# Start-up weight preparation rescheduled: ternary quantisation of the two FFN weights split in two, and the conv2 weights prepared earlier

A Trainium2 kernel in raw Bass, reviewed for correctness before it was run.

## The reference

~~~python
import numpy as np
import jax
import jax.numpy as jnp
def _softmax(x, axis=-1):
    return jax.nn.softmax(x, axis=axis)
def _gelu(x):
    return jax.nn.gelu(x, approximate=True)
def _silu(x):
    return jax.nn.silu(x)
def _sigmoid(x):
    return jax.nn.sigmoid(x)
def _layernorm(x, axis=-1, eps=1e-05):
    m = jnp.mean(x, axis=axis, keepdims=True)
    v = jnp.var(x, axis=axis, keepdims=True)
    return (x - m) / jnp.sqrt(v + eps)
def _scatter_add(tgt, idx, src, axis=0):
    return tgt.at[idx].add(src)
def _segment_sum(src, seg, n):
    return jax.ops.segment_sum(src, seg, n)
kernel_name = 'mk_early_fusion_d1_tok_img1024_r4_e7c503'
def setup_inputs(seed: int=0):
    np.random.seed(seed)
    _w = jnp.asarray
    def _rec_inputs():
        import jax
        import jax.numpy as jnp
        _rk = jax.random.key(seed)
        x = -0.000356955 + 1 * jax.random.normal(jax.random.fold_in(_rk, 1), (32, 3, 224, 224), jnp.float32)
        txt = 0.000100671 + 0.999662 * jax.random.normal(jax.random.fold_in(_rk, 2), (32, 128, 256), jnp.float32)
        return (x, txt)
    x, txt = _rec_inputs()
    def _L0_tok_setup():
        import jax, jax.numpy as jnp
        import numpy as np
        EMBED_DIM = 256
        PATCH = 14
        GRID = 16
        PATCH_DIM = 3 * PATCH * PATCH
        key = jax.random.key(seed)
        k1, k2, k3 = jax.random.split(key, 3)
        x = jax.random.normal(k1, (128, 3, 224, 224), dtype=jnp.float32)
        W = jax.random.normal(k2, (EMBED_DIM, PATCH_DIM), dtype=jnp.float32) * (1.0 / np.sqrt(PATCH_DIM))
        b = jax.random.normal(k3, (EMBED_DIM,), dtype=jnp.float32) * 0.01
        return {'x': x, 'W': W, 'b': b}
    _L0_tok_all = _L0_tok_setup()
    _L0_tok_in = {k: v for k, v in _L0_tok_all.items() if k in ('W', 'b')}
    del _L0_tok_all
    def _L0_attn_setup():
        import jax, jax.numpy as jnp
        import numpy as np
        DIM = 256
        HEADS = 16
        HIDDEN = 512
        EPS = 1e-06
        def _rmsnorm(x, scale):
            norm = jnp.linalg.norm(x, axis=-1, keepdims=True)
            return x * (scale * (x.shape[-1] ** 0.5 + EPS) / norm)
        key = jax.random.key(seed)
        ks = jax.random.split(key, 8)
        B, N, C = (4, 1024, DIM)
        s = 0.02
        return {'x': jax.random.normal(ks[0], (B, N, C), dtype=jnp.float32), 'scale1': jnp.ones((C,), jnp.float32), 'scale2': jnp.ones((C,), jnp.float32), 'gamma': jnp.ones((C,), jnp.float32), 'qkv_w': jax.random.normal(ks[1], (3 * C, C), jnp.float32) * s, 'proj_w': jax.random.normal(ks[2], (C, C), jnp.float32) * s, 'proj_b': jnp.zeros((C,), jnp.float32), 'conv1_w': jax.random.normal(ks[3], (HIDDEN, C), jnp.float32) * s, 'conv1_b': jnp.zeros((HIDDEN,), jnp.float32), 'conv2_w': jax.random.normal(ks[4], (C, HIDDEN), jnp.float32) * s, 'conv2_b': jnp.zeros((C,), jnp.float32)}
    _L0_attn_all = _L0_attn_setup()
    _L0_attn_in = {k: v for k, v in _L0_attn_all.items() if k in ('scale1', 'scale2', 'gamma', 'qkv_w', 'proj_w', 'proj_b', 'conv1_w', 'conv1_b', 'conv2_w', 'conv2_b')}
    del _L0_attn_all
    def _L0_ffn_setup():
        import jax, jax.numpy as jnp
        import numpy as np
        EPS = 1e-06
        LN_EPS = 1e-05
        def _absmean_core(W):
            gamma = jnp.mean(jnp.abs(W)) + EPS
            Ws = W / gamma
            Wq = jnp.sign(Ws) * jnp.minimum(jnp.round(jnp.abs(Ws)), 1.0)
            return (Wq, gamma)
        @jax.custom_vjp
        def absmean(W):
            return _absmean_core(W)[0]
        def _absmean_fwd(W):
            Wq, gamma = _absmean_core(W)
            return (Wq, gamma)
        def _absmean_bwd(gamma, g):
            return (g / gamma,)
        absmean.defvjp(_absmean_fwd, _absmean_bwd)
        def layernorm(x, w, b, eps=LN_EPS):
            mu = jnp.mean(x, axis=-1, keepdims=True)
            var = jnp.mean((x - mu) ** 2, axis=-1, keepdims=True)
            return (x - mu) * jax.lax.rsqrt(var + eps) * w + b
        key = jax.random.key(seed)
        k1, k2, k3 = jax.random.split(key, 3)
        d, h = (256, 1024)
        B, T = (8, 512)
        return {'x': jax.random.normal(k1, (B, T, d), jnp.float32), 'W_fc': jax.random.normal(k2, (h, d), jnp.float32), 'ln_w': jnp.ones((h,), jnp.float32), 'ln_b': jnp.zeros((h,), jnp.float32), 'W_proj': jax.random.normal(k3, (d, h), jnp.float32)}
    _L0_ffn_all = _L0_ffn_setup()
    _L0_ffn_in = {k: v for k, v in _L0_ffn_all.items() if k in ('W_fc', 'ln_w', 'ln_b', 'W_proj')}
    del _L0_ffn_all
    return {'x': x, 'txt': txt, 'L0_tok_W': _L0_tok_in['W'], 'L0_tok_b': _L0_tok_in['b'], 'L0_attn_scale1': _L0_attn_in['scale1'], 'L0_attn_scale2': _L0_attn_in['scale2'], 'L0_attn_gamma': _L0_attn_in['gamma'], 'L0_attn_qkv_w': _L0_attn_in['qkv_w'], 'L0_attn_proj_w': _L0_attn_in['proj_w'], 'L0_attn_proj_b': _L0_attn_in['proj_b'], 'L0_attn_conv1_w': _L0_attn_in['conv1_w'], 'L0_attn_conv1_b': _L0_attn_in['conv1_b'], 'L0_attn_conv2_w': _L0_attn_in['conv2_w'], 'L0_attn_conv2_b': _L0_attn_in['conv2_b'], 'L0_ffn_W_fc': _L0_ffn_in['W_fc'], 'L0_ffn_ln_w': _L0_ffn_in['ln_w'], 'L0_ffn_ln_b': _L0_ffn_in['ln_b'], 'L0_ffn_W_proj': _L0_ffn_in['W_proj']}
def reference(x, txt, L0_tok_W, L0_tok_b, L0_attn_scale1, L0_attn_scale2, L0_attn_gamma, L0_attn_qkv_w, L0_attn_proj_w, L0_attn_proj_b, L0_attn_conv1_w, L0_attn_conv1_b, L0_attn_conv2_w, L0_attn_conv2_b, L0_ffn_W_fc, L0_ffn_ln_w, L0_ffn_ln_b, L0_ffn_W_proj):
    import jax
    import jax.numpy as jnp
    def _L0_tok_ref(x, W, b):
        import jax, jax.numpy as jnp
        import numpy as np
        EMBED_DIM = 256
        PATCH = 14
        GRID = 16
        PATCH_DIM = 3 * PATCH * PATCH
        B, C, H, Wd = x.shape
        patches = x.reshape(B, C, GRID, PATCH, GRID, PATCH)
        patches = patches.transpose(0, 2, 4, 1, 3, 5)
        patches = patches.reshape(B, GRID * GRID, PATCH_DIM)
        return jnp.einsum('bpk,ek->bpe', patches, W) + b
    def _L0_attn_ref(x, scale1, scale2, gamma, qkv_w, proj_w, proj_b, conv1_w, conv1_b, conv2_w, conv2_b):
        import jax, jax.numpy as jnp
        import numpy as np
        DIM = 256
        HEADS = 16
        HIDDEN = 512
        EPS = 1e-06
        def _rmsnorm(x, scale):
            norm = jnp.linalg.norm(x, axis=-1, keepdims=True)
            return x * (scale * (x.shape[-1] ** 0.5 + EPS) / norm)
        B, N, C = x.shape
        h, d = (HEADS, C // HEADS)
        xn = _rmsnorm(x, scale1)
        qkv = jnp.einsum('bnc,fc->bnf', xn, qkv_w)
        qkv = qkv.reshape(B, N, 3, h, d).transpose(2, 0, 3, 1, 4)
        q, k, v = (qkv[0], qkv[1], qkv[2])
        phi = lambda t: jnp.exp(-0.5 * t * t)
        q, k = (phi(q), phi(k))
        kv = jnp.einsum('bhnd,bhne->bhde', k, v)
        z = 1.0 / (jnp.einsum('bhnd,bhd->bhn', q, k.sum(2)) + 1e-06)
        out = jnp.einsum('bhnd,bhde,bhn->bhne', q, kv, z)
        out = out.transpose(0, 2, 1, 3).reshape(B, N, C)
        attn = jnp.einsum('bnc,oc->bno', out, proj_w) + proj_b
        x = x + gamma * attn
        xn2 = _rmsnorm(x, scale2)
        hdd = jax.nn.gelu(jnp.einsum('bnc,hc->bnh', xn2, conv1_w) + conv1_b, approximate=False)
        mlp = jnp.einsum('bnh,ch->bnc', hdd, conv2_w) + conv2_b
        return x + gamma * mlp
    def _L0_ffn_ref(x, W_fc, ln_w, ln_b, W_proj):
        import jax, jax.numpy as jnp
        import numpy as np
        EPS = 1e-06
        LN_EPS = 1e-05
        def _absmean_core(W):
            gamma = jnp.mean(jnp.abs(W)) + EPS
            Ws = W / gamma
            Wq = jnp.sign(Ws) * jnp.minimum(jnp.round(jnp.abs(Ws)), 1.0)
            return (Wq, gamma)
        @jax.custom_vjp
        def absmean(W):
            return _absmean_core(W)[0]
        def _absmean_fwd(W):
            Wq, gamma = _absmean_core(W)
            return (Wq, gamma)
        def _absmean_bwd(gamma, g):
            return (g / gamma,)
        absmean.defvjp(_absmean_fwd, _absmean_bwd)
        def layernorm(x, w, b, eps=LN_EPS):
            mu = jnp.mean(x, axis=-1, keepdims=True)
            var = jnp.mean((x - mu) ** 2, axis=-1, keepdims=True)
            return (x - mu) * jax.lax.rsqrt(var + eps) * w + b
        h = jnp.einsum('btd,hd->bth', x, absmean(W_fc))
        h = jax.nn.gelu(h, approximate=False)
        h = layernorm(h, ln_w, ln_b)
        return jnp.einsum('bth,dh->btd', h, absmean(W_proj))
    h = _L0_tok_ref(x, L0_tok_W, L0_tok_b)
    h = jnp.concatenate([h, txt], axis=1)
    h = h + _L0_attn_ref(_layernorm(h, axis=-1), L0_attn_scale1, L0_attn_scale2, L0_attn_gamma, L0_attn_qkv_w, L0_attn_proj_w, L0_attn_proj_b, L0_attn_conv1_w, L0_attn_conv1_b, L0_attn_conv2_w, L0_attn_conv2_b)
    h = h + _L0_ffn_ref(_layernorm(h, axis=-1), L0_ffn_W_fc, L0_ffn_ln_w, L0_ffn_ln_b, L0_ffn_W_proj)
    return h
_drawn_inputs = setup_inputs
def setup_inputs(seed=0):
    import zlib
    import numpy as np
    out = dict(_drawn_inputs(seed))
    spreads = {'L0_attn_scale1': (1.0, 0.6),
     'L0_attn_scale2': (1.0, 0.6),
     'L0_attn_gamma': (1.0, 0.6),
     'L0_attn_proj_b': (0.0, 0.1),
     'L0_attn_conv1_b': (0.0, 0.535),
     'L0_attn_conv2_b': (0.0, 0.1),
     'L0_ffn_ln_w': (1.0, 0.2),
     'L0_ffn_ln_b': (0.0, 0.1)}
    factors = {'L0_tok_b': 5.374, 'L0_attn_qkv_w': 8.0, 'L0_attn_proj_w': 8.0}
    for name, (base, spread) in spreads.items():
        noise = np.random.default_rng([zlib.crc32(name.encode()), seed]).standard_normal(out[name].shape)
        drawn = base * np.exp(spread * noise) if base else spread * noise
        out[name] = jnp.asarray(drawn.astype(out[name].dtype))
    for name, factor in factors.items():
        out[name] = (out[name] * factor).astype(out[name].dtype)
    return out
~~~

## The kernel before

This version passed the check below.

Parts that the change does not touch are left out, as marked.

~~~python
import numpy as np
from contextlib import ExitStack
import concourse.bass as bass
from concourse import mybir
P = 128
BATCHES = 32
GRID, PATCH, CHANNELS = 16, 14, 3
PATCHES = GRID * GRID
PIXELS = CHANNELS * PATCH * PATCH
TEXT = 128
TOKENS = PATCHES + TEXT
TILES = TOKENS // P
IMAGE_TILES = PATCHES // P
DIM = 256
GROUPS = DIM // P
HEADS, HEAD = 16, 16
GROUP_HEADS = P // HEAD
HIDDEN = 512
HIDDEN_TILES = HIDDEN // P
WIDE = 1024
WIDE_TILES = WIDE // P
PAIRS = WIDE_TILES // 2
FULL = PIXELS // P
REST = PIXELS - FULL * P
LN_EPS = 1e-5
RMS_EPS = 1e-6
WEIGHT_SCALE = 64.0
KV_SCALE = 1.0 / 64
Q_SCALE = 16384.0
OUT_SCALE = 8.0
GELU_SCALE = 16.0
ATTN_SCALE = OUT_SCALE * WEIGHT_SCALE
MLP_SCALE = GELU_SCALE * WEIGHT_SCALE
SQUARE_SCALE = 1.0 / 16
RMS_FACTOR = (DIM ** 0.5 + RMS_EPS) / DIM ** 0.5
DEN_EPS = 1e-6 * Q_SCALE * KV_SCALE
FIRST_LOOPED, LAST_LOOPED = 6, 29
def build(nc, image, text, tok_w, tok_b, columns, rows, qkv_w, proj_w, conv1_w, conv2_w, fc_w,
          ffn_w, out):
    fp32, fp16, bf16 = mybir.dt.float32, mybir.dt.float16, mybir.dt.bfloat16
    ALU, ACT, AX = mybir.AluOpType, mybir.ActivationFunctionType, mybir.AxisListType
    out_v = out.rearrange("b (t p) e -> b p t e", p=P)
    ctx = ExitStack()
    with ctx:
        def sb(name, shape, dt=fp32):
            return ctx.enter_context(nc.sbuf_tensor(name, shape, dt))
        def sem(name):
            return ctx.enter_context(nc.semaphore(name))
# ... lines 49 to 138 left out
        RAW = GROUPS * WIDE
# ... lines 140 to 148 left out
        BANK = 512
        A, B, C, D = (ctx.enter_context(nc.psum_tensor(f"pair_{s}", [P, 2 * BANK], fp32)) for s in "ABCD")
# ... lines 151 to 161 left out
        ND = P + GROUP_HEADS
# ... lines 163 to 168 left out
        sums_ps = A[:, TOKENS:TOKENS + 2 * TILES]
        (tok_loaded, columns_loaded, qkv_loaded, rows_loaded, proj_loaded, conv1_loaded, conv2_loaded,
         fc_loaded, ffn_loaded) = (sem(f"{s}_loaded") for s in (
             "tok", "columns", "qkv", "rows", "proj", "conv1", "conv2", "fc", "ffn"))
        setup_done = sem("setup_done")
        ones_row_set = sem("ones_row_set")
        setup_chain = sem("setup_chain")
        pool_chain = sem("pool_chain")
        tok_ready, qkv_ready, ternary_ready, shift_ready = (
            sem(f"{s}_ready") for s in ("tok", "qkv", "ternary", "shift"))
        absolute_summed = sem("absolute_summed")
        wide_ready = sem("wide_ready")
        bias_ready = sem("bias_ready")
        absolute_taken = sem("absolute_taken")
        compared = sem("compared")
        pe_absolute, pe_shift = sem("pe_absolute"), sem("pe_shift")
        pixels_loaded = [sem(f"pixels_loaded{p}") for p in range(2)]
        text_loaded = [sem(f"text_loaded{p}") for p in range(2)]
# ... lines 187 to 223 left out
        class Step:
            def __init__(self, pair, parity):
                self.looped = not isinstance(pair, int)
                step = 2 * pair + parity
                self.parity = parity
                self.embed, self.attn, self.mlp, self.ffn, self.finish, self.fetch = (
                    step + d if self.looped or 0 <= step + d < BATCHES else None
                    for d in (1, 0, -1, -2, -3, 2))
                if self.looped:
                    self.pair = pair
                else:
                    self.pair = step // 2
        def run(engine, body, ahead=None):
            for step in range(-1, FIRST_LOOPED):
                if ahead and step in ahead:
                    ahead[step]()
                body(Step(step // 2, step % 2))
            with engine.Fori(FIRST_LOOPED // 2, (LAST_LOOPED + 1) // 2) as pair:
                for parity in range(2):
                    body(Step(pair, parity))
            for step in range(LAST_LOOPED + 1, BATCHES + 3):
                body(Step(step // 2, step % 2))
        block = ctx.enter_context(nc.Block())
        @block.sync
        def _(sp):
# ... lines 249 to 263 left out
            sp.dma_start(tok_raw[REST:REST + 1, FULL, :], tok_b[None, :]).then_inc(tok_loaded, 16)
            for dst, src, loaded in ((cols_all[:, :], columns, columns_loaded), (qkv_raw, by_row(qkv_w), qkv_loaded),
                                     (h[0][:, IMAGE_TILES, :], text[0, :, :], text_loaded[0]),
                                     (conv1_raw, by_row(conv1_w), conv1_loaded),
                                     (rows_all[:, :], rows.to_broadcast([P, 3 * DIM]), rows_loaded),
                                     (proj_raw[:, :, :], by_row(proj_w), proj_loaded)):
                sp.dma_start(dst, src).then_inc(loaded, 16)
            fetch_pixels(1, 1)
            for dst, src, loaded in ((conv2_raw, by_row(conv2_w), conv2_loaded),
                                     (fc_raw.rearrange("p (n f) -> p n f", n=GROUPS), by_row(fc_w), fc_loaded),
                                     (ffn_q32, by_row(ffn_w), ffn_loaded)):
                sp.dma_start(dst, src).then_inc(loaded, 16)
            def body(s):
                if s.embed is not None and (s.looped or s.embed > 0):
                    p = 1 - s.parity
                    reached(sp, dve_hx, s.embed - 1)
                    sp.dma_start(h[p][:, IMAGE_TILES, :], text[s.embed, :, :]).then_inc(text_loaded[p], 16)
                if s.fetch is not None and not (isinstance(s.fetch, int) and s.fetch < 2):
                    reached(sp, act_pixels, s.fetch - 1)
                    reached(sp, dve_pixels, s.fetch - 1)
                    fetch_pixels(s.parity, s.fetch)
                if s.finish is not None:
                    p = 1 - s.parity
                    reached(sp, dve_result, s.finish + 1)
                    sp.dma_start(out_v[s.finish, :, :, :], result[p][:, :, :]).then_inc(stored[p], 16)
            run(sp, body)
            for p in range(2):
                sp.wait_ge(stored[p], 16 * (BATCHES // 2))
        @block.gpsimd
        def _(pool):
            G = nc.gpsimd
# ... lines 295 to 313 left out
            G.tensor_copy(block_mask[:, :, :], head_mask[:, :, None].to_broadcast([P, GROUP_HEADS, HEAD])
                          ).then_inc(setup_done, 1)
            def power(dst, src, n, done):
                return G.tensor_tensor(dst, src, minus_half[:, 0:n], ALU.pow).then_inc(done, 1)
            def body(s):
                def add_pair(src, part, done, ready, j):
# ... lines 320 to 324 left out
                    else:
                        reached(pool, done[j - 1], b + 1)
                        first = part[:, :, :]
                    G.tensor_tensor(part[:, :, :], first, src[:, 2 * j:2 * j + 2, :], ALU.add).then_inc(done[j], 1)
                def add_halves(part, total, parts_done, done):
                    b = s.ffn
                    reached(pool, parts_done[PAIRS - 1], b + 1)
                    G.tensor_tensor(total[:, :], part[:, 0, :], part[:, 1, :], ALU.add).then_inc(done, 1)
                def low_total(n):
                    b = s.ffn
                    reached(pool, act_total_hi[n], b + 1)
                    G.tensor_tensor(total_lo[:, n, :], (g_total, square_total)[n][:, :], total_hi[:, n, :],
                                    ALU.subtract).then_inc(pool_total[n], 1)
                def add_g(j):
                    if j == 1:
# ... lines 340 to 345 left out
                if s.finish is not None:
# ... lines 347 to 350 left out
                    G.tensor_tensor(g_var[:, :], g_square_mean[:, :], g_mean_square[:, :],
                                    ALU.subtract).then_inc(pool_g_var, 1)
                    reached(pool, pool_g_var, b + 1)
                    reached(pool, dve_result, b)
# ... lines 355 to 358 left out
                if s.mlp is not None:
                    b = s.mlp
                    reached(pool, dve_mv2, b + 1)
                    G.tensor_tensor(var2[:, :], mv2[:, :, 1], eps[:, 0:TILES], ALU.add).then_inc(pool_var2, 1)
                    reached(pool, pool_var2, b + 1)
                    reached(pool, dve_hn, b)
# ... lines 365 to 370 left out
                if s.embed is not None:
# ... lines 372 to 374 left out
                    power(rstd1[:, 0:TILES], mv1[:, :, 1], TILES, pool_rstd1)
                    G.tensor_tensor(var1[:, :], mv1[:, :, 1], eps[:, 0:TILES], ALU.add).then_inc(pool_var1, 1)
                    reached(pool, pool_var1, b + 1)
                    power(rstd1[:, TILES:2 * TILES], var1[:, :], TILES, pool_rstd1_eps)
                    reached(pool, pool_rstd1, b + 1)
                    G.tensor_tensor(ratio_part[:, 0:TILES], mv1[:, :, 1], rstd1[:, 0:TILES],
                                    ALU.mult).then_inc(pool_ratio_a, 1)
                    reached(pool, pool_rstd1_eps, b + 1)
                    reached(pool, pool_ratio_a, b + 1)
                    G.tensor_tensor(ratio_part[:, TILES:2 * TILES], ratio_part[:, 0:TILES],
                                    rstd1[:, TILES:2 * TILES], ALU.mult).then_inc(pool_ratio_b, 1)
                    reached(pool, pool_ratio_b, b + 1)
                    reached(pool, dve_x1, b - 1)
                    G.tensor_tensor(ratio[p][:, :], ratio_part[:, TILES:2 * TILES], attn_scale[:, 0:TILES],
                                    ALU.mult).then_inc(pool_ratio, 1)
                if s.ffn is not None:
                    add_square(3)
                if s.attn is not None:
                    b = s.attn
                    reached(pool, act_squares1, b + 1)
                    reached(pool, dve_xn, b)
                    power(rms[:, :], squares1[:, :], TILES, pool_rms)
                if s.ffn is not None:
                    add_halves(square_part, square_total, pool_square_part, pool_square_total)
                    low_total(0)
                    low_total(1)
                if s.mlp is not None:
                    b = s.mlp
                    reached(pool, dve_h2, b + 1)
                    reached(pool, dve_result, b - 1)
                    if not s.looped:
                        pool.wait_ge(shift_ready, 1)
                    G.tensor_tensor(h2s[1 - s.parity][:, :, :], h2[:, :, :],
                                    ln_shift[:, None, :].to_broadcast([P, TILES, DIM]), ALU.add).then_inc(pool_h2s, 1)
                if s.attn is not None:
                    b = s.attn
                    reached(pool, dve_hx, b + 1)
                    reached(pool, dve_h2, b)
                    G.tensor_tensor(hxb[:, :, :], hx[:, :, :], mlp_bias[:, None, :].to_broadcast([P, TILES, DIM]),
                                    ALU.add).then_inc(pool_hxb, 1)
            links = [3]
            def link(ins):
                links[0] += 1
                ins.then_inc(pool_chain, 1)
                pool.wait_ge(pool_chain, links[0])
            def biases():
                pool.wait_ge(rows_loaded, 16)
                G.tensor_tensor(mlp_bias[:, :], conv2_b_all, gamma_all, ALU.mult)
                link(G.tensor_tensor(bias_rest[:, :], proj_b_all, gamma_all, ALU.mult))
                link(G.tensor_tensor(bias_rest[:, :], bias_rest[:, :], attn_scale[:, 0:1].to_broadcast([P, DIM]), ALU.mult))
                for part in range(3):
                    at = slice(32 * part, 32 * part + 1)
                    G.tensor_copy(attn_bias[at, :], bias_rest[at, :]).then_inc(bias_ready, 1)
                    pool.wait_ge(bias_ready, part + 1)
                    if part < 2:
                        link(G.tensor_copy(bias_part[:, :], bias_rest[:, :]))
                        link(G.tensor_tensor(bias_rest[:, :], bias_rest[:, :], bias_part[:, :], ALU.subtract))
            def ternary_weights():
                for which, dst in enumerate((fc_q, ffn_q)):
                    flat = dst[:, :, :].rearrange("p n f -> p (n f)")
                    pool.wait_ge(compared, which + 1)
                    last = G.tensor_tensor(flat, flat, below[which], ALU.subtract)
                last.then_inc(ternary_ready, 1)
            def ahead_of_attention():
                biases()
                ternary_weights()
            run(pool, body, {0: ahead_of_attention})
        @block.vector
        def _(dve):
            V = nc.vector
            links = [0]
            def link(ins):
                links[0] += 1
                ins.then_inc(setup_chain, 1)
                dve.wait_ge(setup_chain, links[0])
            def split(hi, lo, src):
                link(V.tensor_copy(hi, src))
                link(V.tensor_tensor(lo, src, hi, ALU.subtract))
            def split_scaled(hi, lo, raw, scale_cols):
                for i in range(GROUPS):
                    last = V.tensor_scalar(hi[:, i, :], raw[:, i, :], scale_cols[:, i:i + 1], None, ALU.mult)
                link(last)
                for i in range(GROUPS):
                    last = V.scalar_tensor_tensor(lo[:, i, :], raw[:, i, :], scale_cols[:, i:i + 1], hi[:, i, :],
                                                  ALU.mult, ALU.subtract)
                link(last)
            V.memset(pixels[0][64:P, FULL, :], 1.0)
            V.memset(pixels[1][64:P, FULL, :], 1.0)
            V.memset(tok_raw[64:P, FULL, :], 1.0).then_inc(ones_row_set, 1)
            def ternary_for_bias():
                dve.wait_ge(ternary_ready, 1)
                V.tensor_copy(ffn_q32, ffn_q[:, :, :])
                V.tensor_copy(ln_w_wide, ln_w_cols[:, :, None].to_broadcast([P, WIDE_TILES, P]))
                V.tensor_copy(ln_b_wide, ln_b_cols[:, :, None].to_broadcast([P, WIDE_TILES, P])
                              ).then_inc(wide_ready, 1)
            def embedding_weights():
                split_pixels(0, 0)
                dve.wait_ge(tok_loaded, 16 * 3)
                link(V.tensor_scalar(tok_hi[:, :, :], tok_raw[:, :, :], WEIGHT_SCALE, None, ALU.mult))
                link(V.scalar_tensor_tensor(tok_lo[:, :, :], tok_raw[:, :, :], WEIGHT_SCALE, tok_hi[:, :, :],
                                            ALU.mult, ALU.subtract))
                V.memset(spacer[:, :], 0.0).then_inc(tok_ready, 1)
                dve.wait_ge(columns_loaded, 16)
                link(V.tensor_scalar(cols_all[:, 0:2 * GROUPS], cols_all[:, 0:2 * GROUPS], RMS_FACTOR * WEIGHT_SCALE,
                                     None, ALU.mult))
                dve.wait_ge(qkv_loaded, 16)
                split_scaled(qkv_hi, qkv_lo, qkv_raw, scale1_cols)
                V.tensor_copy(spacer[:, :], qkv_lo[:, 0, 0:1]).then_inc(qkv_ready, 1)
                conv1_weights()
            def attention_weights():
                dve.wait_ge(setup_done, 1)
                dve.wait_ge(rows_loaded, 16)
                dve.wait_ge(proj_loaded, 16)
                for i in range(GROUPS):
                    last = V.scalar_tensor_tensor(proj_raw[:, i, :], proj_raw[:, i, :], WEIGHT_SCALE,
                                                  gamma_all, ALU.mult, ALU.mult)
                link(last)
                split(proj_hi[:, :, :], proj_lo[:, :, :], proj_raw[:, :, :])
            def mean_absolute():
                dve.wait_ge(pe_absolute, 1)
                V.tensor_scalar(threshold[:, :, 0], D[:, 0:2], 1.0 / (WIDE * DIM), 1e-6, ALU.mult, ALU.add
                                ).then_inc(absolute_taken, 1)
            def compare_ternary():
                dve.wait_ge(absolute_taken, 1)
                V.tensor_scalar(threshold[:, :, 1], threshold[:, :, 0], 0.5, None, ALU.mult)
                link(V.tensor_scalar(threshold[:, :, 2], threshold[:, :, 0], -0.5, None, ALU.mult))
                for which, (raw, above) in enumerate(((fc_raw, fc_q), (ffn_raw, ffn_q))):
                    V.tensor_scalar(below[which], raw, threshold[:, which, 2:3], None, ALU.is_lt)
                    V.tensor_scalar(above[:, :, :].rearrange("p n f -> p (n f)"), raw, threshold[:, which, 1:2], None,
                                    ALU.is_gt).then_inc(compared, 1)
            def conv1_weights():
                dve.wait_ge(conv1_loaded, 16)
                split_scaled(conv1_hi, conv1_lo, conv1_raw, scale2_cols)
            def conv2_weights():
                dve.wait_ge(conv2_loaded, 16)
                for i in range(HIDDEN_TILES):
                    last = V.scalar_tensor_tensor(conv2_raw[:, i, :], conv2_raw[:, i, :], WEIGHT_SCALE, gamma_all,
                                                  ALU.mult, ALU.mult)
                link(last)
                split(conv2_hi[:, :, :], conv2_lo[:, :, :], conv2_raw)
            def shift():
                dve.wait_ge(pe_shift, 1)
                V.tensor_copy(ln_weight_sum[:, :], D[:, DIM:2 * DIM])
                V.tensor_copy(ln_shift[:, :], D[:, 0:DIM]).then_inc(shift_ready, 1)
            def split_pixels(b, p):
                reached(dve, act_pixels, b + 1)
                reached(dve, pe_tok, b)
                V.tensor_tensor(pixels_lo[:, :, :], pixels[p][:, :, :], pixels_hi[:, :, :],
                                ALU.subtract).then_inc(dve_pixels, 1)
            def body(s):
                def low(dst, ps, hi, b, ready, war, war_count, done):
                    reached(dve, ready, b + 1)
                    reached(dve, war, war_count)
                    V.tensor_tensor(dst, ps, hi, ALU.subtract).then_inc(done, 1)
                def split_g(j):
                    b = s.ffn
# ... lines 531 to 536 left out
                    for n in (2 * j, 2 * j + 1):
                        last = V.scalar_tensor_tensor(gw_lo[:, n, :], g[:, n, :], ln_w_cols[:, n:n + 1], gw_hi[:, n, :],
                                                      ALU.mult, ALU.subtract)
                    last.then_inc(dve_gw[j], 1)
                def means():
# ... lines 542 to 544 left out
                    reached(dve, dve_centred, b)
                    V.tensor_scalar(g_mean[:, :], sums_ps[:, 0:TILES], 1.0 / WIDE, None, ALU.mult)
                    V.tensor_scalar(g_minus_mean[:, :], sums_ps[:, 0:TILES], -1.0 / WIDE, None, ALU.mult)
                    V.tensor_scalar(g_square_mean[:, :], sums_ps[:, TILES:2 * TILES], 1.0 / (WIDE * SQUARE_SCALE ** 2), LN_EPS,
                                    ALU.mult, ALU.add).then_inc(dve_g_means, 1)
                def finish():
                    b, p = s.finish, 1 - s.parity
# ... lines 552 to 554 left out
                    stores = s.pair - 2 if s.parity == 0 else s.pair - 1
                    if s.looped or stores > 0:
                        dve.wait_ge(stored[p], 16 * stores)
                    for t in range(TILES):
                        last = V.scalar_tensor_tensor(result[p][:, t, :], ln_weight_sum[:, :], g_minus_mean[:, t:t + 1],
                                                      product[:, t, :], ALU.mult, ALU.add)
                    last.then_inc(dve_centred, 1)
                    reached(dve, dve_centred, b + 1)
                    reached(dve, pool_g_rstd, b + 1)
                    reached(dve, pool_h2s, b + 1)
                    for t in range(TILES):
                        last = V.scalar_tensor_tensor(result[p][:, t, :], result[p][:, t, :], g_rstd[:, t:t + 1],
                                                      h2s[p][:, t, :], ALU.mult, ALU.add)
                    last.then_inc(dve_result, 1)
                if s.attn is not None:
                    b = s.attn
                    reached(dve, act_k01, b + 1)
                    reached(dve, pe_kv, b)
                    V.tensor_scalar(v[:, 0:2, :, 0:P].rearrange("p t g n -> p (t g) n"),
                                    kv01_ps[:, :, DIM:2 * DIM].rearrange("p t (g n) -> p t g n", g=GROUPS),
                                    1.0 / WEIGHT_SCALE, None, ALU.mult).then_inc(dve_v01, 1)
                    reached(dve, act_k2, b + 1)
                    V.tensor_scalar(v[:, 2, :, 0:P], kv2_ps[:, DIM:2 * DIM].rearrange("p (g n) -> p g n", g=GROUPS),
                                    1.0 / WEIGHT_SCALE, None, ALU.mult).then_inc(dve_v2, 1)
                    if not s.looped and b == 0:
                        conv2_weights()
                        mean_absolute()
                if s.mlp is not None:
                    low(xT_lo[:, :, :], xT_ps, xT_hi[:, :, :], s.mlp, act_xT, pe_hid23, s.mlp, dve_xT)
                if s.ffn is not None:
                    low(hT_lo[:, :, :], hT_ps, hT_hi[:, :, :], s.ffn, act_hT, pe_g[PAIRS - 1], s.ffn, dve_hT)
                if s.finish is not None and s.attn is not None:
                    means()
                    finish()
                if s.attn is not None:
                    b = s.attn
                    reached(dve, act_q, b + 1)
                    reached(dve, pe_read, b)
                    V.tensor_scalar(q_hi[:, :, :], q[:, :, :], Q_SCALE, None, ALU.mult).then_inc(dve_q_hi, 1)
                    reached(dve, dve_q_hi, b + 1)
                    V.scalar_tensor_tensor(q_lo[:, :, :], q[:, :, :], Q_SCALE, q_hi[:, :, :], ALU.mult,
                                           ALU.subtract).then_inc(dve_q, 1)
                if s.mlp is not None:
                    b = s.mlp
                    for at, ready, hi_done, done in ((0, act_hid01, dve_hid01_hi, dve_hid01),
# ... lines 600 to 605 left out
                        V.scalar_tensor_tensor(hid_lo[:, at:at + 2, :], hid[:, at:at + 2, :], GELU_SCALE,
                                               hid_hi[:, at:at + 2, :], ALU.mult, ALU.subtract).then_inc(done, 1)
                if s.attn is not None:
                    b = s.attn
# ... lines 610 to 620 left out
                    reached(dve, dve_kv_hi, b + 1)
                    V.tensor_tensor(kv_lo[:, :, :], kv[:, :, :], kv_hi[:, :, :], ALU.subtract).then_inc(dve_kv, 1)
                if s.finish is not None and s.attn is None:
                    means()
                    if s.ffn is None:
                        finish()
                if s.ffn is not None:
                    split_g(0)
                    split_g(1)
                if s.finish is not None and s.attn is None and s.ffn is not None:
                    finish()
                if s.mlp is not None:
# ... lines 633 to 636 left out
                    V.scalar_tensor_tensor(h2[:, :, :], mlp_ps, 1.0 / MLP_SCALE, hxb[:, :, :], ALU.mult,
                                           ALU.add).then_inc(dve_h2, 1)
                    reached(dve, dve_h2, b + 1)
                    for t in range(TILES):
# ... lines 641 to 647 left out
                if s.attn is not None:
                    b = s.attn
                    reached(dve, pe_read, b + 1)
                    V.tensor_scalar(den[:, :, :, :], read_ps[:, :, :, P:ND], DEN_EPS, 1.0 / OUT_SCALE,
                                    ALU.add, ALU.mult).then_inc(dve_den, 1)
                    reached(dve, dve_den, b + 1)
                    V.reciprocal(z[:, :, :, :], den[:, :, :, :]).then_inc(dve_z, 1)
                    reached(dve, dve_z, b + 1)
                    reached(dve, pe_readT, b)
                    for n in range(GROUPS):
                        last = V.tensor_tensor(
                            read[:, :, n * P:(n + 1) * P].rearrange("p t (a c) -> p t a c", c=HEAD),
                            read_ps[:, n, :, 0:P].rearrange("p t (a c) -> p t a c", c=HEAD),
                            z[:, n, :, :][:, :, :, None].to_broadcast([P, TILES, GROUP_HEADS, HEAD]), ALU.mult)
                    last.then_inc(dve_read, 1)
                    if not s.looped and b == 0:
                        compare_ternary()
                if s.ffn is not None:
                    split_g(2)
                    split_g(3)
                if s.embed is not None:
                    b, p = s.embed, 1 - s.parity
                    reached(dve, act_h, b + 1)
                    dve.wait_ge(text_loaded[p], 16 * (s.pair + 1 if s.parity == 0 else s.pair + 2))
                    for t in range(TILES):
                        last = V.bn_stats(stats1[:, t, :], h[p][:, t, :])
                    last.then_inc(dve_stats1, 1)
                    reached(dve, dve_stats1, b + 1)
                    reached(dve, pool_ratio_a, b)
                    V.memset(spacer[:, :], 0.0)
                    for t in range(TILES):
                        last = V.bn_aggr(mv1[:, t, :], stats1[:, t, :])
# ... lines 680 to 684 left out
                if s.embed is not None:
# ... lines 686 to 688 left out
                    for t in range(TILES):
                        last = V.tensor_scalar(a[p][:, t, :], h[p][:, t, :], mv1[:, t, 0:1], rstd1[:, t:t + 1],
                                               ALU.subtract, ALU.mult)
                    last.then_inc(dve_a, 1)
                if s.attn is not None:
# ... lines 694 to 697 left out
                    for t in range(TILES):
                        last = V.scalar_tensor_tensor(x1[:, t, :], a[p][:, t, :], ratio[p][:, t:t + 1],
                                                      attn_ps[:, t, :], ALU.mult, ALU.add)
                    last.then_inc(dve_x1, 1)
                if s.embed is not None:
                    for c in range(GROUPS):
                        low(aT_lo[:, c, :], aT_ps[:, c, :], aT_hi[:, c, :], s.embed, act_aT[c], pe_q, s.embed, dve_aT[c])
                if s.attn is not None:
# ... lines 706 to 708 left out
                    V.scalar_tensor_tensor(hx[:, :, :], x1[:, :, :], 1.0 / ATTN_SCALE, h[p][:, :, :], ALU.mult,
                                           ALU.add).then_inc(dve_hx, 1)
                if s.mlp is not None:
                    b = s.mlp
                    reached(dve, pool_rstd2, b + 1)
                    reached(dve, pe_hT, b)
                    for t in range(TILES):
                        last = V.tensor_scalar(hn[:, t, :], h2[:, t, :], mv2[:, t, 0:1], rstd2[:, t:t + 1],
                                               ALU.subtract, ALU.mult)
                    last.then_inc(dve_hn, 1)
                if s.attn is not None:
                    b = s.attn
                    reached(dve, pool_rms, b + 1)
                    reached(dve, pe_xT, b)
                    for t in range(TILES):
                        last = V.tensor_scalar(xn[:, t, :], x1[:, t, :], rms[:, t:t + 1], DIM ** 0.5, ALU.mult, ALU.mult)
                    last.then_inc(dve_xn, 1)
            run(dve, body, {-1: embedding_weights, 0: attention_weights, 1: ternary_for_bias, 2: shift})
        @block.scalar
        def _(act):
            S = nc.scalar
            act.wait_ge(setup_done, 1)
            S.activation(unread_exp[:, :], eps[:, 0:1], ACT.Exp).then_inc(act_exp_table, 1)
            def high_pixels(b, p, loaded):
                act.wait_ge(pixels_loaded[p], 32 * loaded)
                reached(act, pe_tok, b)
                S.activation(pixels_hi[:, :, :], pixels[p][:, :, :], ACT.Copy).then_inc(act_pixels, 1)
            def absolute_sums():
                act.wait_ge(fc_loaded, 16)
                act.wait_ge(ffn_loaded, 16)
                for n, raw in enumerate((fc_raw, ffn_raw)):
                    last = S.activation(unread_abs[n], raw, ACT.Abs, accum_out=absolute_sum[:, n:n + 1])
                last.then_inc(absolute_summed, 1)
            def body(s):
                def high(dst, ps, b, ready, war, war_count, done):
                    reached(act, ready, b + 1)
                    reached(act, war, war_count)
                    S.activation(dst, ps, ACT.Copy).then_inc(done, 1)
                def gelu(j):
                    b = s.ffn
# ... lines 749 to 844 left out
            def ahead_of_embedding():
                high_pixels(0, 0, 1)
                act.wait_ge(columns_loaded, 16)
            run(act, body, {-1: ahead_of_embedding, 0: absolute_sums})
        @block.tensor
        def _(pe):
            T = nc.tensor
            def ahead_of_embedding():
                pe.wait_ge(tok_ready, 1)
            def ahead_of_attention():
                pe.wait_ge(qkv_ready, 1)
            def mean_absolute():
                pe.wait_ge(setup_done, 1)
                pe.wait_ge(absolute_summed, 1)
                T.matmul(D[:, 0:2], ones_f[:, :], absolute_sum[:, :], start=True, stop=True).then_inc(pe_absolute, 1)
            def ahead_of_ffn():
                pe.wait_ge(wide_ready, 1)
# ... lines 862 to 868 left out
                last.then_inc(pe_shift, 1)
            def three(dst, pairs, bias=None):
                products = []
                for (s_hi, s_lo), (m_hi, m_lo) in pairs:
                    products += [(s_hi, m_hi), (s_hi, m_lo), (s_lo, m_hi)]
                if bias is not None:
                    products.append((ones_bf[:, :], bias))
                for n, (stationary, mov) in enumerate(products):
                    last = T.matmul(dst, stationary, mov, start=n == 0, stop=n == len(products) - 1)
                return last
            def tile(x, c, t):
                return x[:, c, t * P:(t + 1) * P]
            def turn(ps, src, groups_done=None):
# ... lines 882 to 886 left out
                return last
            def body(s):
                def keys_values(t, ps):
                    return three(ps, [((tile(aT_hi, c, t), tile(aT_lo, c, t)),
                                             (qkv_hi[:, c, DIM:], qkv_lo[:, c, DIM:])) for c in range(GROUPS)])
                def wide(j):
                    for half in range(2):
                        w = slice((2 * j + half) * P, (2 * j + half + 1) * P)
                        n = 0
                        for c in range(GROUPS):
                            for part in (hT_hi, hT_lo):
                                last = T.matmul(g_ps[j][:, half, :], fc_q[:, c, w], part[:, c, :], start=n == 0, stop=n == 3)
                                n += 1
                    last.then_inc(pe_g[j], 1)
                def narrow(t):
                    n = 0
                    for w in range(WIDE_TILES):
                        if t == 0 and w % 2 == 0:
                            reached(pe, dve_gw[w // 2], s.ffn + 1)
                        for part in (gw_hi, gw_lo):
                            last = T.matmul(ffn_ps[t], tile(part, w, t), ffn_q[:, w, :], start=n == 0,
                                            stop=n == 2 * WIDE_TILES - 1)
                            n += 1
# ... lines 910 to 935 left out
                if s.ffn is not None:
# ... lines 937 to 941 left out
                    else:
                        reached(pe, dve_x1, BATCHES)
                    if s.finish is not None and s.attn is not None:
                        sums()
                    turn(hT_ps, hn).then_inc(pe_hT, 1)
# ... lines 947 to 957 left out
                if s.mlp is not None:
                    b = s.mlp
                    reached(pe, dve_xT, b + 1)
                    for n, (ps, done) in enumerate(((hid01_ps, pe_hid01), (hid23_ps, pe_hid23))):
                        if n and s.attn is not None:
                            reached(pe, act_q_square, s.attn + 1)
# ... lines 964 to 1018 left out
                if s.attn is not None:
# ... lines 1020 to 1024 left out
                    elif b == 0:
                        pe.wait_ge(absolute_taken, 1)
                    for t in range(TILES):
                        for n in range(GROUPS):
# ... lines 1029 to 1084 left out
_INS = ["image", "text", "tok_w", "tok_b", "columns", "rows", "qkv_w", "proj_w", "conv1_w", "conv2_w",
        "fc_w", "ffn_w"]
def kernel(x, txt, L0_tok_W, L0_tok_b, L0_attn_scale1, L0_attn_scale2, L0_attn_gamma, L0_attn_qkv_w,
# ... lines 1088 to 1102 left out
    for name, array in zip(_INS, given):
        array = np.ascontiguousarray(array)
        arrays[f"in_{name}"] = array
        args.append(nc.dram_tensor(f"in_{name}", array.shape, mybir.dt.from_np(array.dtype),
                                   kind="ExternalInput").ap())
    out = nc.dram_tensor("out", (BATCHES, TOKENS, DIM), mybir.dt.float32, kind="ExternalOutput").ap()
# ... lines 1109 to 1112 left out
~~~

## The change

The pass that reduces the two FFN weights to -1, 0 and 1 is cut in two, so the Vector engine and GpSimd no longer do it as one long stretch in the first attention step. `compare(0)` stays behind the first attention read, and `compare(1)` moves to the boundary before step 1. GpSimd subtracts the first half after its `ratio` for batch 1, and the second half at a point where its own step-0 results are already out. The fp32 copy and the widened LayerNorm columns for the shift matmuls move into step 1. The conv2 weights join `attention_weights`, which shortens the Vector engine's path inside step 0.

~~~diff
--- before.py
+++ after.py
@@ -386,8 +386,10 @@
                     reached(pool, pool_ratio_b, b + 1)
                     reached(pool, dve_x1, b - 1)
                     G.tensor_tensor(ratio[p][:, :], ratio_part[:, TILES:2 * TILES], attn_scale[:, 0:TILES],
                                     ALU.mult).then_inc(pool_ratio, 1)
+                    if not s.looped and b == 1:
+                        ternary(0)
                 if s.ffn is not None:
                     add_square(3)
                 if s.attn is not None:
                     b = s.attn
@@ -411,8 +413,10 @@
                     reached(pool, dve_hx, b + 1)
                     reached(pool, dve_h2, b)
                     G.tensor_tensor(hxb[:, :, :], hx[:, :, :], mlp_bias[:, None, :].to_broadcast([P, TILES, DIM]),
                                     ALU.add).then_inc(pool_hxb, 1)
+                    if not s.looped and b == 0:
+                        ternary(1)
             links = [3]
             def link(ins):
                 links[0] += 1
                 ins.then_inc(pool_chain, 1)
@@ -428,18 +432,13 @@
                     pool.wait_ge(bias_ready, part + 1)
                     if part < 2:
                         link(G.tensor_copy(bias_part[:, :], bias_rest[:, :]))
                         link(G.tensor_tensor(bias_rest[:, :], bias_rest[:, :], bias_part[:, :], ALU.subtract))
-            def ternary_weights():
-                for which, dst in enumerate((fc_q, ffn_q)):
-                    flat = dst[:, :, :].rearrange("p n f -> p (n f)")
-                    pool.wait_ge(compared, which + 1)
-                    last = G.tensor_tensor(flat, flat, below[which], ALU.subtract)
-                last.then_inc(ternary_ready, 1)
-            def ahead_of_attention():
-                biases()
-                ternary_weights()
-            run(pool, body, {0: ahead_of_attention})
+            def ternary(which):
+                flat = (fc_q, ffn_q)[which][:, :, :].rearrange("p n f -> p (n f)")
+                pool.wait_ge(compared, which + 1)
+                G.tensor_tensor(flat, flat, below[which], ALU.subtract).then_inc(ternary_ready, 1)
+            run(pool, body, {0: biases})
         @block.vector
         def _(dve):
             V = nc.vector
             links = [0]
@@ -461,9 +460,9 @@
             V.memset(pixels[0][64:P, FULL, :], 1.0)
             V.memset(pixels[1][64:P, FULL, :], 1.0)
             V.memset(tok_raw[64:P, FULL, :], 1.0).then_inc(ones_row_set, 1)
             def ternary_for_bias():
-                dve.wait_ge(ternary_ready, 1)
+                dve.wait_ge(ternary_ready, 2)
                 V.tensor_copy(ffn_q32, ffn_q[:, :, :])
                 V.tensor_copy(ln_w_wide, ln_w_cols[:, :, None].to_broadcast([P, WIDE_TILES, P]))
                 V.tensor_copy(ln_b_wide, ln_b_cols[:, :, None].to_broadcast([P, WIDE_TILES, P])
                               ).then_inc(wide_ready, 1)
@@ -489,30 +488,32 @@
                     last = V.scalar_tensor_tensor(proj_raw[:, i, :], proj_raw[:, i, :], WEIGHT_SCALE,
                                                   gamma_all, ALU.mult, ALU.mult)
                 link(last)
                 split(proj_hi[:, :, :], proj_lo[:, :, :], proj_raw[:, :, :])
-            def mean_absolute():
-                dve.wait_ge(pe_absolute, 1)
-                V.tensor_scalar(threshold[:, :, 0], D[:, 0:2], 1.0 / (WIDE * DIM), 1e-6, ALU.mult, ALU.add
-                                ).then_inc(absolute_taken, 1)
-            def compare_ternary():
-                dve.wait_ge(absolute_taken, 1)
-                V.tensor_scalar(threshold[:, :, 1], threshold[:, :, 0], 0.5, None, ALU.mult)
-                link(V.tensor_scalar(threshold[:, :, 2], threshold[:, :, 0], -0.5, None, ALU.mult))
-                for which, (raw, above) in enumerate(((fc_raw, fc_q), (ffn_raw, ffn_q))):
-                    V.tensor_scalar(below[which], raw, threshold[:, which, 2:3], None, ALU.is_lt)
-                    V.tensor_scalar(above[:, :, :].rearrange("p n f -> p (n f)"), raw, threshold[:, which, 1:2], None,
-                                    ALU.is_gt).then_inc(compared, 1)
-            def conv1_weights():
-                dve.wait_ge(conv1_loaded, 16)
-                split_scaled(conv1_hi, conv1_lo, conv1_raw, scale2_cols)
-            def conv2_weights():
                 dve.wait_ge(conv2_loaded, 16)
                 for i in range(HIDDEN_TILES):
                     last = V.scalar_tensor_tensor(conv2_raw[:, i, :], conv2_raw[:, i, :], WEIGHT_SCALE, gamma_all,
                                                   ALU.mult, ALU.mult)
                 link(last)
                 split(conv2_hi[:, :, :], conv2_lo[:, :, :], conv2_raw)
+            def mean_absolute():
+                dve.wait_ge(pe_absolute, 1)
+                V.tensor_scalar(threshold[:, :, 0], D[:, 0:2], 1.0 / (WIDE * DIM), 1e-6, ALU.mult, ALU.add
+                                ).then_inc(absolute_taken, 1)
+            def compare(which):
+                raw, above = ((fc_raw, fc_q), (ffn_raw, ffn_q))[which]
+                if which == 0:
+                    dve.wait_ge(fc_loaded, 16)
+                    dve.wait_ge(ffn_loaded, 16)
+                    dve.wait_ge(absolute_taken, 1)
+                    V.tensor_scalar(threshold[:, :, 1], threshold[:, :, 0], 0.5, None, ALU.mult)
+                    link(V.tensor_scalar(threshold[:, :, 2], threshold[:, :, 0], -0.5, None, ALU.mult))
+                V.tensor_scalar(below[which], raw, threshold[:, which, 2:3], None, ALU.is_lt)
+                V.tensor_scalar(above[:, :, :].rearrange("p n f -> p (n f)"), raw, threshold[:, which, 1:2], None,
+                                ALU.is_gt).then_inc(compared, 1)
+            def conv1_weights():
+                dve.wait_ge(conv1_loaded, 16)
+                split_scaled(conv1_hi, conv1_lo, conv1_raw, scale2_cols)
             def shift():
                 dve.wait_ge(pe_shift, 1)
                 V.tensor_copy(ln_weight_sum[:, :], D[:, DIM:2 * DIM])
                 V.tensor_copy(ln_shift[:, :], D[:, 0:DIM]).then_inc(shift_ready, 1)
@@ -576,9 +577,8 @@
                     reached(dve, act_k2, b + 1)
                     V.tensor_scalar(v[:, 2, :, 0:P], kv2_ps[:, DIM:2 * DIM].rearrange("p (g n) -> p g n", g=GROUPS),
                                     1.0 / WEIGHT_SCALE, None, ALU.mult).then_inc(dve_v2, 1)
                     if not s.looped and b == 0:
-                        conv2_weights()
                         mean_absolute()
                 if s.mlp is not None:
                     low(xT_lo[:, :, :], xT_ps, xT_hi[:, :, :], s.mlp, act_xT, pe_hid23, s.mlp, dve_xT)
                 if s.ffn is not None:
@@ -660,9 +660,11 @@
                             read_ps[:, n, :, 0:P].rearrange("p t (a c) -> p t a c", c=HEAD),
                             z[:, n, :, :][:, :, :, None].to_broadcast([P, TILES, GROUP_HEADS, HEAD]), ALU.mult)
                     last.then_inc(dve_read, 1)
                     if not s.looped and b == 0:
-                        compare_ternary()
+                        compare(0)
+                    elif not s.looped and b == 1:
+                        ternary_for_bias()
                 if s.ffn is not None:
                     split_g(2)
                     split_g(3)
                 if s.embed is not None:
@@ -722,9 +724,9 @@
                     reached(dve, pe_xT, b)
                     for t in range(TILES):
                         last = V.tensor_scalar(xn[:, t, :], x1[:, t, :], rms[:, t:t + 1], DIM ** 0.5, ALU.mult, ALU.mult)
                     last.then_inc(dve_xn, 1)
-            run(dve, body, {-1: embedding_weights, 0: attention_weights, 1: ternary_for_bias, 2: shift})
+            run(dve, body, {-1: embedding_weights, 0: attention_weights, 1: lambda: compare(1), 2: shift})
         @block.scalar
         def _(act):
             S = nc.scalar
             act.wait_ge(setup_done, 1)
~~~

## The check

The check is the build for the chip, then a run in the instruction-level simulator with its race detector on. The run must end, and the outputs must be finite and agree with the reference within bounds. The ways it can end:

A. it passes
B. a data race: two accesses to the same memory (SBUF, PSUM or DRAM) that nothing orders, a PSUM bank conflict among them
C. a semaphore race: a wait that different increments can meet, or an increment or clear that is not ordered with a wait and can change what the wait sees
D. deadlock or hang: instructions wait on each other for ever, whether the build finds the cycle, the simulator stops, or the run times out
E. NaN or inf turns up in an output or on the way
F. wrong values: finite, but they differ from the reference by more than the check allows
G. a read of memory that was never written or still holds another tile's data, or an access out of bounds
H. the build refuses the kernel: no space, an operand or instruction that the hardware rules do not allow, or a check of the builder such as low-precision accumulation
I. the chip stops the program with an error

## The review, before the run

Steps map as embed = step+1, attn = step, mlp = step-1, ffn = step-2. All new calls are guarded by `not s.looped` or sit in `ahead`, so each is emitted once.

**Deadlock, the first risk.** The new chain, traced per engine:
- GpSimd `ternary(0)` runs at embed 1, which is step 0, and waits `compared` >= 1. `compare(0)` comes after `dve_read` for attn 0. It precedes the Vector engine's step-0 `bn_stats`/`bn_aggr`, whose `mv1` GpSimd has already consumed. The wait is met on arrival.
- `ternary(1)` ends GpSimd's step 0 and waits `compared` >= 2. The second increment is in `compare(1)`, after the Vector engine's step 0. That step needs `pool_rstd1` and `pool_rms` from GpSimd, both issued before `ternary(1)`. `hxb` for batch 0 is also issued before it and is not read until step 1.
- `ternary_for_bias` in Vector step 1 waits `ternary_ready` >= 2. Both increments are in GpSimd's step 0, so no cycle.
- GpSimd's step-1 `h2s` waits `shift_ready`, which `shift` sets before Vector step 2. It needs `pe_shift`, which needs `wide_ready` from Vector step 1. `pool_rms` for attn 1 comes before `h2s`, so step 1 can finish.
- `ahead_of_ffn` on PE waits `wide_ready`. If it ran before PE step 1 it would now cycle with `pe_read` for attn 1. Its `run` line is not shown. However, it writes `D`, which `shift` reads only before Vector step 2, and the `absolute_taken` wait before the attention read matmuls suggests they use `D` every step. The version that passed therefore needed it before step 2, as the name says.

**Semaphore counts.**
- `compared`: two increments, both from the Vector engine, in order.
- `ternary_ready`: now two increments, both from GpSimd, and the wait was raised to 2.
- `wide_ready`, `absolute_taken` and `shift_ready` keep one increment each.
- `setup_chain` links are numbered in trace order, so moving linked operations keeps the numbers consistent.
- `fc_loaded` and `ffn_loaded` get one DMA of 16 each, so the extra waits are redundant and harmless.

**Buffers.**
- `fc_q`, `ffn_q`: Vector writes, then `compared`, then GpSimd updates in place, then `ternary_ready`, then Vector, then `wide_ready`, then PE. First use in `wide(0)` is in step 2. Ordered.
- `ffn_q32` shares memory with `ffn_raw`. `compare(1)` reads it before `ternary_for_bias` overwrites it, ordered through `compared` and `ternary_ready`. ACT's absolute sums are ordered through `absolute_summed` and `pe_absolute`.
- `threshold`: the linked wait in `compare(0)` covers the later read in `compare(1)`.
- `conv2_raw`: the DMA is issued before SP's `run`, with no shown wait in front that depends on step 0. `attention_weights` waits `conv2_loaded`, and `gamma_all` is covered by `rows_loaded`. PE needs `conv2_hi` only in step 1, behind later Vector increments.
- PSUM `D[:, 0:2]`: `mean_absolute` stays in the same slot, so the `absolute_taken` guard still holds. The shift matmuls only start later than before.

**Least trusted place: `below[1]`.** GpSimd now reads it while Vector step 1 may already be running. Before, Vector step 1 started after `ternary_ready`. If `below[1]` were laid over a buffer written in step 1, such as `hid`, this would be a race. The layout lines are not shown. It needs 2048 elements. `hid_hi` and `hid_lo` have 4*384 = 1536, and `xT` and `h2` have 768. The natural hosts are the 8*384 = 3072-element FFN buffers (`g`, `gw_hi`, `gw_lo`), first written in step 2 behind `wide_ready`. `below[0]` is safe regardless: `pool_rms` follows `ternary(0)` and Vector step 0 waits on it.

**Python and numerics.** `ternary` is defined after `body` but before `run`, so the closure resolves. The arithmetic and rounding are unchanged, and no operand shape or dtype changes.

Chances: A 87, B 5, C 1, D 4, E 0.5, F 1, G 0.5, H 0.5, I 0.5.

Forecast: A.

## The result

The version passed the check.

## Which parts matter

Each of these was run through the same check:

- the change without its part at lines 465 to 465 (from `dve.wait_ge(ternary_ready, 1)`) of the kernel before: failed with a data race ("RaceCondition: Single-core race (core 0) / READ(ffn_q) without proper synchronization with prior op WRITE(ffn_q) which is Pool instruction #45, but this READ is only synchronized with Pool instructions through #44. / Prior Instruction I-266 :  PL TensorTensor wait:S[compared]>=2 out=[dt.float16@ffn_q_set:[[2048, 128], [1, 2048]]] in=[dt.float16@ffn_q_set:[[2048, 128], [1, 2048]], dt.float16@gw_lo_set:[[3072, 128], [1, 2048]]] op=AluOpType.subtract  update:S[ternary_ready]++1")

## Why

The change holds because each moved stage still lies between its producer and its consumer, and the one semaphore whose meaning changed had its wait raised with it.

**`ffn_q` between GpSimd and Vector.** This is the place a run decides. The old code put one increment on `ternary_ready`, after both subtractions. The new `ternary(which)` increments once per call, so the count is 1 after `fc_q` and 2 after `ffn_q`. `ternary_for_bias` copies `ffn_q`, so it must have the second, and it says `dve.wait_ge(ternary_ready, 2)`.

With that wait left at 1 the check failed with a data race: "READ(ffn_q) without proper synchronization with prior op WRITE(ffn_q)". The prior operation waits `S[compared]>=2` and updates `S[ternary_ready]++1`, so it is `ternary(1)`. A wait of 1 is met by `ternary(0)` alone, which says nothing about `ffn_q`. In that run the read was ordered only "through #44", one GpSimd instruction too few.

**`below[1]`.** The same message gives `gw_lo_set` as the second input of that subtraction, with a row of 3072 elements of which 2048 are read. So GpSimd's scratch input lies in the storage of `gw_lo`. Vector writes `gw_lo` in `split_g`, under `s.ffn`, which is step - 2 and first exists in step 2. Vector passes `dve.wait_ge(ternary_ready, 2)` in step 1, so the scratch has been read before it is overwritten. A scratch laid over a buffer that Vector writes in step 1 ahead of that wait would have raced (not run).

**Order of waits.** In GpSimd's step 0 the sequence is `ternary(0)`, then `power(rms[:, :], ...)`, then the `hxb` addition, then `ternary(1)`. Vector's step 0 runs `compare(0)`, later waits `pool_rms`, and only after the step ends runs `compare(1)`. `ternary(0)` may stand ahead of `pool_rms` because `compare(0)` stands ahead of Vector's wait for it. `ternary(1)` may not. At the earlier place GpSimd would wait for `compare(1)` while Vector waited in step 0 for `pool_rms`, which GpSimd had still to issue: a deadlock (not run).

**`wide_ready`.** It now comes after `dve_read` for batch 1, and that needs `pe_read` from PE's step 1. PE's `ahead_of_ffn` waits `wide_ready`, so it must not stand before step 1. The `run` line for PE is left out, but the run that ended rules that position out. `shift` still waits `pe_shift` ahead of Vector's step 2, and GpSimd's `h2s` waits `shift_ready` after it has issued `pool_rms` for batch 1.

**Values.** Every `V.` and `G.` operation kept its operands and dtypes. The threshold operations are done once, in `compare(0)`, and the linked wait covers `compare(1)`. `ffn_raw` is read in `compare(1)` before `ternary_for_bias` writes `ffn_q32`, ordered through `compared` and `ternary_ready`.

**Not settled.** The added waits on `fc_loaded` and `ffn_loaded` look redundant: ACT waits for both before `absolute_summed`, PE waits for that before `pe_absolute`, and the earlier version passed without them. No run of the new version leaves them out. The conv2 move and the separate placement of each half were not run apart. Where `below[0]` lies is not shown.

## On a chip

The pass settles ordering and values in the simulator but says nothing of whether start-up became faster, and no timing is shown. `ternary(1)` may now overlap Vector work of step 1, and by the Trainium skill's SBUF page a GpSimd instruction that reads SBUF and a Vector instruction with two SBUF inputs, or in a 2-port mode, block each other, so some of the overlap could be lost on a chip.

## The review in hindsight

The forecast was right. Two steps decided it. One was the count: "`ternary_ready`: now two increments, both from GpSimd, and the wait was raised to 2". The run with the wait left at 1 raced on exactly that edge. The other was the step-by-step trace showing that `pool_rms` is issued before `ternary(1)`, which closes the possible deadlock.

The place it trusted least was `below[1]`. Without the layout lines it argued from sizes that the host was one of the 3072-element FFN buffers. The tool message from the reduced version confirms this: the operand is in `gw_lo_set` with a row of 3072. It also inferred correctly that `ahead_of_ffn` could not stand before PE's step 1, although that line was not printed.

Two small gaps are real. The raised wait is checked as a number in a list. The review does not say that a wait of 1 would still be met, by the subtraction on the other tensor, and would leave the copy of `ffn_q` unordered. That makes the line look like bookkeeping, while it is the only part shown by a run to be needed. The review also calls `below[0]` safe regardless of where it lies, because Vector's step 0 waits for `pool_rms`. In the lines shown Vector writes `a`, `x1`, `aT_lo` and `hx` between `compare(0)` and that wait, so the wait would not cover a scratch laid over one of these.

## What to carry to other kernels

When a stage that signalled once at its end is split into parts that each signal, go to every wait on that semaphore and work out which part its reader needs. A wait left at the old count can be met by the first part alone, without a hang, and a reader that needs the second part then races with it unless something else orders the two, as the run with the wait at 1 showed. When work is moved later, also find which storage its scratch operands share and check that the next writer of that storage comes behind a wait on the work.
